# Separate completion signal for the softmax denominators, and a new order of routing steps in the vector engine's attention loop

A Trainium2 kernel in raw Bass, reviewed for correctness before it was run.

## The reference

~~~python
import numpy as np
import jax
import jax.numpy as jnp
def _softmax(x, axis=-1):
    return jax.nn.softmax(x, axis=axis)
def _gelu(x):
    return jax.nn.gelu(x, approximate=True)
def _silu(x):
    return jax.nn.silu(x)
def _sigmoid(x):
    return jax.nn.sigmoid(x)
def _layernorm(x, axis=-1, eps=1e-05):
    m = jnp.mean(x, axis=axis, keepdims=True)
    v = jnp.var(x, axis=axis, keepdims=True)
    return (x - m) / jnp.sqrt(v + eps)
def _scatter_add(tgt, idx, src, axis=0):
    return tgt.at[idx].add(src)
def _segment_sum(src, seg, n):
    return jax.ops.segment_sum(src, seg, n)
kernel_name = 'mk_flamingo_gated_d1_seqx_r8_32e749'
def setup_inputs(seed: int=0):
    np.random.seed(seed)
    _w = jnp.asarray
    def _rec_inputs():
        import jax
        import jax.numpy as jnp
        _rk = jax.random.key(seed)
        x = 7.22e-05 + 1 * jax.random.normal(jax.random.fold_in(_rk, 1), (16, 256, 128), jnp.float32)
        _lenS = 256 - jax.random.randint(jax.random.fold_in(_rk, 7), (16,), 0, max(1, 256 // 4) + 1, jnp.int32)
        _lenS2 = 64 - jax.random.randint(jax.random.fold_in(_rk, 8), (16,), 0, max(1, 64 // 4) + 1, jnp.int32)
        _ctx_1024P = jax.random.normal(jax.random.fold_in(_rk, 11), (16, 16, 128), jnp.float32)
        _ctx_1024c = jax.random.dirichlet(jax.random.fold_in(_rk, 511), 0.3 * jnp.ones((16,), jnp.float32), (16, 64))
        _ctx_1024t = jnp.einsum('bsk,bkd->bsd', _ctx_1024c, _ctx_1024P)
        _ctx_1024t = _ctx_1024t * jax.lax.rsqrt(jnp.mean(jnp.square(_ctx_1024t)) + 1e-12) * 0.953939
        ctx_1024 = 4.13588e-05 + 0.999923 * (_ctx_1024t + 0.3 * jax.random.normal(jax.random.fold_in(_rk, 611), (16, 64, 128), jnp.float32))
        _validS = jnp.arange(256)[None, :] < _lenS[:, None]
        _validS2 = jnp.arange(64)[None, :] < _lenS2[:, None]
        _causal = jnp.tril(jnp.ones((256, 256), dtype=bool))
        mask_1x1xSxS2_ik0 = jnp.where(jnp.broadcast_to(_validS2[0:1, None, None, :], (1, 1, 256, 64)), 0, 1).astype(jnp.int32)
        _g = jax.random.normal(jax.random.fold_in(_rk, 9001), (2, 1), jnp.float32)
        _g = jnp.sign(_g) * jnp.maximum(jnp.abs(_g), 1.0) + (_g == 0) * 1.0
        g_xattn = _g[0]
        g_ffn = _g[1]
        return (x, ctx_1024, mask_1x1xSxS2_ik0, g_xattn, g_ffn)
    x, ctx_1024, mask_1x1xSxS2_ik0, g_xattn, g_ffn = _rec_inputs()
    def _L0_xattn_setup():
        import jax, jax.numpy as jnp
        import numpy as np
        import math
        D_MODEL = 128
        N_HEADS = 16
        D_K = D_MODEL // N_HEADS
        B, S = (4, 256)
        key = jax.random.key(seed)
        ks = jax.random.split(key, 11)
        sc = 1.0 / math.sqrt(D_MODEL)
        inp = {'q': jax.random.normal(ks[0], (B, S, D_MODEL), jnp.float32), 'k': jax.random.normal(ks[1], (B, S, D_MODEL), jnp.float32), 'v': jax.random.normal(ks[2], (B, S, D_MODEL), jnp.float32), 'mask': jnp.tril(jnp.ones((S, S), jnp.int32))[None, None], 'wq': jax.random.normal(ks[3], (D_MODEL, D_MODEL), jnp.float32) * sc, 'bq': jnp.zeros((D_MODEL,), jnp.float32), 'wk': jax.random.normal(ks[4], (D_MODEL, D_MODEL), jnp.float32) * sc, 'bk': jnp.zeros((D_MODEL,), jnp.float32), 'wv': jax.random.normal(ks[5], (D_MODEL, D_MODEL), jnp.float32) * sc, 'bv': jnp.zeros((D_MODEL,), jnp.float32), 'wo': jax.random.normal(ks[6], (D_MODEL, D_MODEL), jnp.float32) * sc, 'bo': jnp.zeros((D_MODEL,), jnp.float32)}
        return inp
    _L0_xattn_all = _L0_xattn_setup()
    _L0_xattn_in = {k: v for k, v in _L0_xattn_all.items() if k in ('wq', 'bq', 'wk', 'bk', 'wv', 'bv', 'wo', 'bo')}
    del _L0_xattn_all
    def _L0_ffn_setup():
        import jax, jax.numpy as jnp
        import numpy as np
        DIM = 128
        HIDDEN = 512
        E = 8
        B, S = (2, 512)
        key = jax.random.key(seed)
        ks = jax.random.split(key, 8)
        sd = 1.0 / np.sqrt(DIM)
        sh = 1.0 / np.sqrt(HIDDEN)
        return {'x': jax.random.normal(ks[0], (B, S, DIM), dtype=jnp.float32), 'router_w': jax.random.uniform(ks[1], (DIM, E), jnp.float32, -sd, sd), 'router_b': jax.random.uniform(ks[2], (E,), jnp.float32, -sd, sd), 'w1': jax.random.uniform(ks[3], (E, DIM, 2 * HIDDEN), jnp.float32, -sd, sd), 'b1': jax.random.uniform(ks[4], (E, 2 * HIDDEN), jnp.float32, -sd, sd), 'w2': jax.random.uniform(ks[5], (E, HIDDEN, DIM), jnp.float32, -sh, sh), 'b2': jax.random.uniform(ks[6], (E, DIM), jnp.float32, -sh, sh)}
    _L0_ffn_all = _L0_ffn_setup()
    _L0_ffn_in = {k: v for k, v in _L0_ffn_all.items() if k in ('router_w', 'router_b', 'w1', 'b1', 'w2', 'b2')}
    del _L0_ffn_all
    return {'x': x, 'ctx_1024': ctx_1024, 'mask_1x1xSxS2_ik0': mask_1x1xSxS2_ik0, 'g_xattn': g_xattn, 'g_ffn': g_ffn, 'L0_xattn_wq': _L0_xattn_in['wq'], 'L0_xattn_bq': _L0_xattn_in['bq'], 'L0_xattn_wk': _L0_xattn_in['wk'], 'L0_xattn_bk': _L0_xattn_in['bk'], 'L0_xattn_wv': _L0_xattn_in['wv'], 'L0_xattn_bv': _L0_xattn_in['bv'], 'L0_xattn_wo': _L0_xattn_in['wo'], 'L0_xattn_bo': _L0_xattn_in['bo'], 'L0_ffn_router_w': _L0_ffn_in['router_w'], 'L0_ffn_router_b': _L0_ffn_in['router_b'], 'L0_ffn_w1': _L0_ffn_in['w1'], 'L0_ffn_b1': _L0_ffn_in['b1'], 'L0_ffn_w2': _L0_ffn_in['w2'], 'L0_ffn_b2': _L0_ffn_in['b2']}
def reference(x, ctx_1024, mask_1x1xSxS2_ik0, g_xattn, g_ffn, L0_xattn_wq, L0_xattn_bq, L0_xattn_wk, L0_xattn_bk, L0_xattn_wv, L0_xattn_bv, L0_xattn_wo, L0_xattn_bo, L0_ffn_router_w, L0_ffn_router_b, L0_ffn_w1, L0_ffn_b1, L0_ffn_w2, L0_ffn_b2):
    import jax
    import jax.numpy as jnp
    def _L0_xattn_ref(q, k, v, mask, wq, bq, wk, bk, wv, bv, wo, bo):
        import jax, jax.numpy as jnp
        import numpy as np
        import math
        D_MODEL = 128
        N_HEADS = 16
        D_K = D_MODEL // N_HEADS
        B, S = (4, 256)
        b = q.shape[0]
        def split_heads(x):
            return x.reshape(b, -1, N_HEADS, D_K).transpose(0, 2, 1, 3)
        qh = split_heads(q @ wq + bq)
        kh = split_heads(k @ wk + bk)
        vh = split_heads(v @ wv + bv)
        scores = jnp.einsum('bhqd,bhkd->bhqk', qh, kh) / math.sqrt(D_K)
        scores = jnp.where(mask == 0, jnp.float32(-1000000000.0), scores)
        attn = jax.nn.softmax(scores, axis=-1)
        ctx = jnp.einsum('bhqk,bhkd->bhqd', attn, vh)
        ctx = ctx.transpose(0, 2, 1, 3).reshape(b, -1, D_MODEL)
        return ctx @ wo + bo
    def _L0_ffn_ref(x, router_w, router_b, w1, b1, w2, b2):
        import jax, jax.numpy as jnp
        import numpy as np
        DIM = 128
        HIDDEN = 512
        E = 8
        B, S = (2, 512)
        logits = jnp.einsum('bsd,de->bse', x, router_w) + router_b
        probs = jax.nn.softmax(logits, axis=-1)
        top1 = jnp.argmax(probs, axis=-1)
        out = jnp.zeros_like(x)
        for i in range(E):
            h = jnp.einsum('bsd,df->bsf', x, w1[i]) + b1[i]
            a, g = jnp.split(h, 2, axis=-1)
            y = jnp.einsum('bsh,hd->bsd', a * jax.nn.sigmoid(g), w2[i]) + b2[i]
            out = out + jnp.where((top1 == i)[..., None], y, 0.0)
        return out
    x = x + jnp.tanh(g_xattn[0]) * _L0_xattn_ref(_layernorm(x, axis=-1), ctx_1024, ctx_1024, mask_1x1xSxS2_ik0, L0_xattn_wq, L0_xattn_bq, L0_xattn_wk, L0_xattn_bk, L0_xattn_wv, L0_xattn_bv, L0_xattn_wo, L0_xattn_bo)
    x = x + jnp.tanh(g_ffn[0]) * _L0_ffn_ref(_layernorm(x, axis=-1), L0_ffn_router_w, L0_ffn_router_b, L0_ffn_w1, L0_ffn_b1, L0_ffn_w2, L0_ffn_b2)
    return x
_drawn_inputs = setup_inputs
def setup_inputs(seed=0):
    import zlib
    import numpy as np
    out = dict(_drawn_inputs(seed))
    spreads = {'L0_xattn_bq': (0.0, 0.1),
     'L0_xattn_bk': (0.0, 0.8),
     'L0_xattn_bv': (0.0, 0.1),
     'L0_xattn_bo': (0.0, 0.1)}
    factors = {'L0_ffn_b1': 4.347}
    for name, (base, spread) in spreads.items():
        noise = np.random.default_rng([zlib.crc32(name.encode()), seed]).standard_normal(out[name].shape)
        drawn = base * np.exp(spread * noise) if base else spread * noise
        out[name] = jnp.asarray(drawn.astype(out[name].dtype))
    for name, factor in factors.items():
        out[name] = (out[name] * factor).astype(out[name].dtype)
    return out
~~~

## The kernel before

This version passed the check below.

Parts that the change does not touch are left out, as marked.

~~~python
from contextlib import ExitStack
import concourse.bass as bass
from concourse import mybir
ALU = mybir.AluOpType
ACT = mybir.ActivationFunctionType
AX = mybir.AxisListType
F32 = mybir.dt.float32
F32R = mybir.dt.float32r
BF16 = mybir.dt.bfloat16
I32 = mybir.dt.int32
P = 128
MASKED = -(2.0 ** 100)
def need(eng, sem, value):
    if isinstance(value, int) and value <= 0:
        return
    eng.wait_ge(sem, value)
def gated_xattn_moe(nc, x, ctx_in, mask, g_xattn, g_ffn, wq, bq, wk, bk, wv, bv, wo, bo,
                    router_w, router_b, w1, b1, w2, b2, out):
    B, S, D = x.shape
    C = ctx_in.shape[1]
    H = 16
    DK = D // H
    E = router_w.shape[1]
    F2 = w1.shape[2]
    F = F2 // 2
    FB = F // P
    TB = S // P
    T = B * TB
    N = B * S
    G = 4
    HG = H // G
    SLOT = P // G
    H2 = H // 2
    PAIRS = H // 2
    SCALE = float(DK) ** -0.5
    EPS = 1e-5
    CH = 4
    CT = T // CH
    NF = 4
    FP = NF // 2
    SG = 4
    KB = B // 2
    ROW = 2 * D + 8
    REGION = N + P
    FT = T + E - 1
    SPARE = FT - T
    ROWS = E * REGION + SPARE * P
    NO_TOKEN = 2 * N
    GT = 4 * TB
    GROUPS = [(0, 3), (3, 6), (6, 9), (9, 11), (11, 13), (13, 16)]
    LAST_GROUP = len(GROUPS) - 1
    EARLY = 3
    ET = GROUPS[EARLY][1] * TB
    T1 = (ET * P - E * (P - 1)) // P
    T2 = FT - T1
    routed_by = {}
    for n, (b0, b1_) in enumerate(GROUPS):
        for b in range(b0, b1_):
            routed_by[b] = n
    LATE = B - 4
    logits_at = {b: b + (3 if b < LATE else 2) for b in range(B)}
    choose_at = [logits_at[b_end - 1] for b0, b_end in GROUPS]
    place_at = [n + 1 for n in choose_at]
    choose_at[LAST_GROUP] = place_at[LAST_GROUP] = B + 9
    routed = nc.dram_tensor("routed_rows", (ROWS, ROW), F32, kind="Internal").ap()
    pad_block = routed[E * REGION:E * REGION + P, :].rearrange("(a b) r -> a (b r)", a=16)
    out_rows = out.rearrange("b s d -> (b s) d")
    with ExitStack() as stack:
        def sb(name, shape, dt=F32):
            return stack.enter_context(nc.sbuf_tensor("sb_" + name, shape, dt))
        def sem(name):
            return stack.enter_context(nc.semaphore(name))
# ... lines 73 to 156 left out
        NR = T1
# ... lines 158 to 163 left out
        fr = k4[:, :, :, :].rearrange("p b h c -> p (b h c)")[:, 0:NR * ROW].rearrange("p (k r) -> p k r", k=NR)
        q_flat = qT[:, :, :].rearrange("p b s -> p (b s)")
        sig = q_flat[:, 0:2 * F].rearrange("p (k f) -> p k f", k=2)
        hid = q_flat[:, 2 * F:4 * F].rearrange("p (k f) -> p k f", k=2)
        table = q_flat[0:1, 2048:2816]
        past = table[:, 0:T2 * E].rearrange("p (t e) -> p t e", e=E)
        jumps = table[:, 256:256 + T2 * E].rearrange("p (t e) -> p t e", e=E)
        count, part, full, cum, jump, cum2, jump2, step_e = (
            table[:, 512 + 8 * k:520 + 8 * k] for k in range(8))
        count_i = count.bitcast(I32)
        taken = table[:, 580:580 + E + 1]
        r_sum = table[:, 600:600 + T2]
        e_sum = table[:, 640:640 + T2]
        pT_flat = pT[:, :, :, :].rearrange("p q a s -> p q (a s)")
        pT_all = pT[:, :, :, :].rearrange("p q a s -> p (q a s)")
        kT = pT_all[:, B * C:2 * B * C].rearrange("p (b c) -> p b c", c=C)
        tile_i = pT_all[0:1, 0:T2 * E].bitcast(I32).rearrange("p (t e) -> p t e", e=E)
        ctx_flat = ctx_sb[:, :, :].rearrange("p a d -> p (a d)")
        tile_0 = ctx_flat[0:1, 0:T2 * E].rearrange("p (t e) -> p t e", e=E)
        def bank(name, n=1):
            return stack.enter_context(nc.psum_tensor("ps_" + name, [P, n * 512], F32))
        psA = bank("A", 2)
        psB = [bank(f"B{g}") for g in range(G)]
        psO = bank("O")
        psY = bank("Y")
        shift_parts = shift[:, :, :].rearrange("p t (g x) -> p t g x", g=G)
        tops = top[:, :, :, :].rearrange("p a t (g h) -> p a t g h", g=G)
        psY16 = psY[:, :].bitcast(BF16)
        psM16 = psB[3][:, :].bitcast(BF16)
        ctx_sem, mask_sem, wk_sem, wv_sem, wqk_sem, w_in, w_big = (
            sem(n) for n in ("ctx_sem", "mask_sem", "wk_sem", "wv_sem", "wqk_sem", "w_in", "w_big"))
        x_in = [sem(f"x_in{c}") for c in range(CH)]
        const_pool, const_dve = sem("const_pool"), sem("const_dve")
        pads_in = sem("pads_in")
        ctx_psum, ctx_evac, ctx_evac1, shift_zero, mask_dve, mask_psum, mask_evac = (
            sem(n) for n in ("ctx_psum", "ctx_evac", "ctx_evac1", "shift_zero", "mask_dve", "mask_psum", "mask_evac"))
        k_psum, k_evac, k4_ready, k8_act, k8_dve = (
            sem(n) for n in ("k_psum", "k_evac", "k4_ready", "k8_act", "k8_dve"))
        one_ready, qm_pool = sem("one_ready"), sem("qm_pool")
        v_psum, v_ready, v_zero, wv_swapped = sem("v_psum"), sem("v_ready"), sem("v_zero"), sem("wv_swapped")
        tanh_done, bv_ready, bo_psum, bo_sum, bo_ready, b1_turned, b1_ready, b2_ready = (
            sem(n) for n in ("tanh_done", "bv_ready", "bo_psum", "bo_sum", "bo_ready", "b1_turned", "b1_ready", "b2_ready"))
        stats_done, rstd_ready, xh_dve, xh_act = (sem(n) for n in ("stats_done", "rstd_ready", "xh_dve", "xh_act"))
        rstd_step, rstd2_step = sem("rstd_step"), sem("rstd2_step")
        t_psum, t_evac, q_psum, q_ready, qm_ready = (
            sem(n) for n in ("t_psum", "t_evac", "q_psum", "q_ready", "qm_ready"))
        a_psum, a_max, shift_hi, shift_ready, shift_psum, sm_ready = (
            sem(n) for n in ("a_psum", "a_max", "shift_hi", "shift_ready", "shift_psum", "sm_ready"))
        b_psum, p_ready, pv_done, inv_ready, o_ready = (
            sem(n) for n in ("b_psum", "p_ready", "pv_done", "inv_ready", "o_ready"))
        wo_psum, xb_ready, x2_ready, st2_done, mv2_ready, rstd2_ready, h_ready = (
            sem(n) for n in ("wo_psum", "xb_ready", "x2_ready", "st2_done", "mv2_ready", "rstd2_ready", "h_ready"))
        sigmoid_set = sem("sigmoid_set")
        t2_psum, t2_evac, lg_psum, lg_ready = (sem(n) for n in ("t2_psum", "t2_evac", "lg_psum", "lg_ready"))
        route_dve, onehot_ready, rank_psum, rank_read, region_ready, pos_ready, scattered = (
            sem(n) for n in ("route_dve", "onehot_ready", "rank_psum", "rank_read", "region_ready", "pos_ready", "scattered"))
        table_dve, table1_ready, table_ready, pad_ready, padded = (
            sem(n) for n in ("table_dve", "table1_ready", "table_ready", "pad_ready", "padded"))
        scattered1, w1_act = sem("scattered1"), sem("w1_act")
        row_in = [sem(f"row_in{k}") for k in range(NR)]
        stored = [sem(f"stored{k}") for k in range(NR)]
        fo_ready = [sem(f"fo_ready{k}") for k in range(NR)]
        fx_psum, fx_ready, w1_ready, g_psum, a_psum2, sig_ready, hid_ready, y_psum, res_ready = (
            sem(n) for n in ("fx_psum", "fx_ready", "w1_ready", "g_psum", "a_psum2", "sig_ready", "hid_ready", "y_psum",
                             "res_ready"))
        W_IN = 8 * 16
        W_PARTS = 4
        W_BIG = (2 * W_PARTS + 1) * 16
        IDENT = 2
        CONSTANTS = 14
        FIRST = -1
        def streamed(b):
            return NF <= b < B
        def turned_by(b):
            return FP + b - NF + 1
        def in_pair(b):
            return b // 2 + 1 if b < NF else turned_by(b)
        def up_bank(k):
            return (psA[:, 0:512], psB[3][:, :])[k]
        def gate_bank(k):
            return (psA[:, 512:1024], psB[2][:, :])[k]
        def turn2_bank(b):
            return psB[1] if b < B - 2 else psB[0]
        def rank_bank(n):
            return psB[2] if n < LAST_GROUP else psB[0]
        def has(b):
            return 0 <= b < B
        block = stack.enter_context(nc.Block())
        @block.sync
        def _(sp):
            sp.dma_start(ctx_sb[:, :, :], ctx_in.rearrange("(a b) k d -> (b k) a d", b=2)).then_inc(ctx_sem, 16)
            sp.dma_start(w_k[:, :], wk).then_inc(wk_sem, 16)
            xv = x.rearrange("b (t p) d -> p (b t) d", p=P)
            for c in range(CH):
                sp.dma_start(xr[:, c * CT:(c + 1) * CT, 0:D], xv[:, c * CT:(c + 1) * CT, :]).then_inc(x_in[c], 16)
                if c == 0:
                    sp.dma_start(w_v[:, :], wv).then_inc(wv_sem, 16)
            sp.dma_start(gates[:, 0:1], g_xattn.rearrange("(o n) -> o n", o=1).to_broadcast([P, 1])).then_inc(w_in, 16)
# ... lines 262 to 300 left out
        def _(pool):
# ... lines 302 to 365 left out
            for i in range(0, B):
                room = 3 if i in (B - 4, B - 3) else 2
                if i < B - 1 and sent < ready:
                    pool.wait_ge(b_psum, G * (i + 1))
                    scatter(sent)
                    sent += 1
                    room -= 1
                if 0 < i < B - 1:
                    rstd_2(i - 1)
                for n, (b0, b_end) in enumerate(GROUPS):
                    if place_at[n] == i and n <= EARLY:
                        ready = b_end * TB
                if i == B - 1:
                    pool.wait_ge(p_ready, G * (B - 1) + 1)
                while sent < ready and room:
                    scatter(sent)
                    sent += 1
# ... lines 383 to 419 left out
            for t in range(FT):
# ... lines 421 to 431 left out
                else:
                    store(kept)
                    kept += 1
                    if t % 3 == 2 and t > 11 and kept < t:
                        store(kept)
                        kept += 1
# ... lines 438 to 441 left out
        def _(act):
# ... lines 443 to 515 left out
            def exps(i):
                need(act, pv_done, i)
                if i == 0:
                    act.wait_ge(k4_ready, 2 * HG)
                    act.wait_ge(k8_dve, H2)
                for g in range(G):
                    act.wait_ge(b_psum, G * i + g + 1)
                    act.activation(pT[:, g, :, :].rearrange("p a s -> p (a s)"), psB[g][:, :], ACT.Exp, scale=SCALE)\
                        .then_inc(p_ready, 1)
            def norm2(b):
                par = b % 2
# ... lines 527 to 543 left out
            def shifts(b):
                act.wait_ge(shift_psum, b + 1)
                need(act, b_psum, G * (b - 1))
                act.activation(sm[:, b % 2, :], psY16[:, 0:S], ACT.Copy).then_inc(sm_ready, 1)
            for i in range(FIRST, B - 1):
                if has(i):
                    exps(i)
                if has(i - 3) and logits_at[i - 3] == i:
                    logits_out(i - 3)
                if streamed(i + 3):
# ... lines 554 to 556 left out
                if streamed(i + 4):
                    rows_out(i + 4)
                if has(i - 2) and logits_at[i - 2] == i:
                    logits_out(i - 2)
                if has(i - 1):
# ... lines 562 to 618 left out
        def _(dve):
# ... lines 620 to 665 left out
            def normalize(j):
                dve.wait_ge(rstd_ready, 2 * j + 1)
                for k in range(0, 4, 2):
                    t = 4 * j + k
                    dve.tensor_scalar(xh[:, j % 2, k, :], xr[:, t, 0:D], mv1[:, t, 0:1], rstd1[:, t:t + 1],
                                      ALU.subtract, ALU.mult).then_inc(xh_dve, 1)
            def keys4(c, h):
                dve.wait_ge(k_evac, c + 1)
                dve.tensor_scalar(k4[:, KB * c:KB * c + KB, h, :], kT[:, KB * c:KB * c + KB, :], head4[:, h:h + 1], None,
                                  ALU.mult).then_inc(k4_ready, 1)
            def keys8(c, h):
                dve.wait_ge(k_evac, c + 1)
                dve.tensor_scalar(k8[:, KB * c:KB * c + KB, h, :], kT[:, KB * c:KB * c + KB, :], head8[:, h:h + 1], None,
                                  ALU.mult).then_inc(k8_dve, 1)
            statistics(0)
            dve.wait_ge(wv_sem, 16)
            for k in range(2):
                dve.tensor_copy(w_vp[:, :].rearrange("p (g k r) -> p g k r", k=2, r=16)[:, :, k, :],
                                w_v[:, :].rearrange("p (g k r) -> p g k r", k=2, r=16)[:, :, 1 - k, :])\
                    .then_inc(wv_swapped, 1)
            statistics(1)
            dve.wait_ge(mask_psum, 1)
            dve.tensor_copy(maskT[:, :], psM16[:, 0:S]).then_inc(mask_evac, 1)
            for h in range(HG, H2):
                keys8(0, h)
            normalize(0)
            statistics(2)
            keys4(0, 0)
            keys4(0, 1)
            normalize(1)
            keys4(0, 2)
            keys4(0, 3)
            dve.tensor_copy(tile_0[:, :, :], tile_i[:, :, :]).then_inc(const_dve, 1)
            queries(0)
            keys4(1, 0)
            def biases():
                dve.wait_ge(w_in, W_IN)
                dve.tensor_copy(b_vb[:, :], b_v[:, 0:1].to_broadcast([P, P])).then_inc(bv_ready, 1)
            def output_bias():
                dve.wait_ge(bo_psum, 1)
                dve.tensor_tensor(bo_g[:, :], psO[:, P:2 * P], b_o[:, :], ALU.add).then_inc(bo_sum, 1)
                dve.tensor_copy(b1T[:, :, :].rearrange("p e k -> p (e k)"), psO[:, 0:E * F2 // P])\
                    .then_inc(b1_ready, 1)
                dve.wait_ge(bo_sum, 1)
                dve.wait_ge(tanh_done, 1)
                dve.tensor_scalar(bo_g[:, :], bo_g[:, :], tanh_g[:, 0:1], None, ALU.mult).then_inc(bo_ready, 1)
            dve.wait_ge(const_dve, 12)
            def invert(b):
                dve.wait_ge(pv_done, b + 1)
                need(dve, o_ready, b)
                dve.reciprocal(inv[:, :], psO[:, S:2 * S]).then_inc(inv_ready, 1)
                dve.wait_ge(inv_ready, b + 1)
                need(dve, wo_psum, b)
                dve.tensor_tensor(oT[:, :], psO[:, 0:S], inv[:, :], ALU.mult).then_inc(o_ready, 1)
            def maximum(b, t):
                dve.wait_ge(a_psum, TB * b + t + 1)
                dve.tensor_reduce(top[:, b % 2, t, :], psA[:, :].rearrange("p (h k) -> p h k", k=C), AX.X,
                                  ALU.max).then_inc(a_max, 1)
            def add_residual(b):
                dve.wait_ge(wo_psum, b + 1)
                dve.wait_ge(xb_ready, b + 1)
                dve.scalar_tensor_tensor(out=xr[:, TB * b:TB * (b + 1), 0:D],
                                         in0=psY[:, 0:S].rearrange("p (t d) -> p t d", d=D),
                                         scalar=tanh_g[:, 0:1], in1=xr[:, TB * b:TB * (b + 1), 0:D],
                                         op0=ALU.mult, op1=ALU.add).then_inc(x2_ready, 1)
            def statistics2(b):
                dve.wait_ge(x2_ready, b + 1)
                for k in range(TB):
                    dve.bn_stats(st2[:, k, :], xr[:, TB * b + k, 0:D]).then_inc(st2_done, 1)
            def moments2(b):
                dve.wait_ge(st2_done, TB * (b + 1))
                need(dve, rstd2_ready, 2 * (b - 1))
                for k in range(TB):
                    dve.bn_aggr(mv2[:, b % 2, k, :], st2[:, k, :]).then_inc(mv2_ready, 1)
            def shift_high(b):
                dve.wait_ge(a_max, TB * (b + 1))
                need(dve, shift_psum, b)
                if b == 0:
                    dve.wait_ge(shift_zero, 1)
                dve.tensor_scalar(shift_parts[:, :, :, 0:HG], tops[:, b % 2, :, :, :], -1.0, None, ALU.mult)\
                    .then_inc(shift_hi, 1)
            def shift_low(b):
                dve.wait_ge(shift_hi, b + 1)
                dve.scalar_tensor_tensor(out=shift_parts[:, :, :, HG:2 * HG], in0=tops[:, b % 2, :, :, :], scalar=-1.0,
                                         in1=shift_parts[:, :, :, 0:HG], op0=ALU.mult, op1=ALU.subtract)\
                    .then_inc(shift_ready, 1)
            def choose(n):
                b0, b_end = GROUPS[n]
                t0, t1 = b0 * TB, b_end * TB
                nt = t1 - t0
                r = 7 * n
                dve.wait_ge(lg_ready, b_end)
                dve.tensor_tensor(lg[:, 0:nt, :], lg_raw[:, t0:t1, :], b_r[:, None, :].to_broadcast([P, nt, E]), ALU.add)\
                    .then_inc(route_dve, 1)
                dve.wait_ge(route_dve, r + 1)
                dve.tensor_reduce(lmax[:, 0:nt], lg[:, 0:nt, :], AX.X, ALU.max).then_inc(route_dve, 1)
                dve.wait_ge(route_dve, r + 2)
                dve.tensor_tensor(leq[:, 0:nt, :], lg[:, 0:nt, :], lmax[:, 0:nt, None].to_broadcast([P, nt, E]),
                                  ALU.is_equal).then_inc(route_dve, 1)
                dve.wait_ge(route_dve, r + 3)
                dve.tensor_tensor(lrev[:, 0:nt, :], leq[:, 0:nt, :], rev_expert[:, None, :].to_broadcast([P, nt, E]),
                                  ALU.mult).then_inc(route_dve, 1)
                dve.wait_ge(route_dve, r + 4)
                dve.tensor_reduce(lbest[:, 0:nt], lrev[:, 0:nt, :], AX.X, ALU.max).then_inc(route_dve, 1)
                dve.wait_ge(route_dve, r + 5)
                dve.tensor_tensor(onehot[:, t0:t1, :], lrev[:, 0:nt, :], lbest[:, 0:nt, None].to_broadcast([P, nt, E]),
                                  ALU.is_equal).then_inc(onehot_ready, 1)
            def place(n):
                b0, b_end = GROUPS[n]
                t0, t1 = b0 * TB, b_end * TB
                nt = t1 - t0
                r = 7 * n
                dve.wait_ge(rank_psum, n + 1)
                need(dve, region_ready, n)
                dve.tensor_tensor(slot[:, 0:nt, :], rank_bank(n)[:, 0:nt * E].rearrange("p (t e) -> p t e", e=E),
                                  region0[:, None, :].to_broadcast([P, nt, E]), ALU.add).then_inc(route_dve, 1)
                dve.wait_ge(route_dve, r + 6)
                dve.tensor_tensor(region0[:, :], rank_bank(n)[:, nt * E:(nt + 1) * E], region0[:, :], ALU.add)\
                    .then_inc(region_ready, 1)
                dve.tensor_tensor(slot1[:, 0:nt, :], slot[:, 0:nt, :], onehot[:, t0:t1, :], ALU.mult).then_inc(route_dve, 1)
                dve.wait_ge(route_dve, r + 7)
                with nc.allow_low_precision(reason="row numbers: integers below 2**24"):
                    dve.tensor_reduce(pos[:, t0:t1], slot1[:, 0:nt, :], AX.X, ALU.add).then_inc(pos_ready, 1)
            for i in range(FIRST, B - 1):
                if has(i - 1):
                    invert(i - 1)
                if has(i + 1):
                    maximum(i + 1, 0)
                if i == FIRST:
                    queries(1)
                    biases()
                if i == 0:
                    output_bias()
                    statistics(3)
                if has(i - 1):
                    add_residual(i - 1)
                    statistics2(i - 1)
                    moments2(i - 1)
                for n, (b0, b_end) in enumerate(GROUPS):
                    if place_at[n] == i:
                        place(n)
                if has(i + 1):
                    maximum(i + 1, 1)
                if has(i + 1):
                    shift_high(i + 1)
                    shift_low(i + 1)
                if i == FIRST:
                    for h in range(1, HG):
                        keys4(1, h)
                    for h in range(HG, H2):
                        keys8(1, h)
                if 0 <= i < 4:
                    statistics(4 + i)
                for n, (b0, b_end) in enumerate(GROUPS):
                    if choose_at[n] == i:
                        choose(n)
            chain = [0]
            def link(ins):
                chain[0] += 1
                ins.then_inc(table_dve, 1)
                dve.wait_ge(table_dve, chain[0])
            def first_table():
                link(dve.tensor_tensor(count_i, region0[0:1, :], region_first[0:1, :], ALU.subtract))
                link(dve.tensor_scalar(count_i, count_i, -P, None, ALU.bitwise_and))
                link(dve.tensor_copy(full, count_i))
                link(dve.tensor_tensor_scan(cum, full, zero_e[:, :], 0.0, ALU.add, ALU.add))
                link(dve.tensor_scalar(jump, full, -1.0, float(REGION), ALU.mult, ALU.add))
                link(dve.tensor_tensor(past[:, 0:T1, :], tile_0[:, 0:T1, :], cum[:, None, :].to_broadcast([1, T1, E]), ALU.is_ge))
                link(dve.tensor_tensor(jumps[:, 0:T1, :], past[:, 0:T1, :], jump[:, None, :].to_broadcast([1, T1, E]), ALU.mult))
                with nc.allow_low_precision(reason="expert numbers: integers below 8"):
                    dve.tensor_reduce(tile_expert[:, 0:T1], past[:, 0:T1, :], AX.X, ALU.add).then_inc(table1_ready, 1)
                link(dve.tensor_reduce(r_sum[:, 0:T1], jumps[:, 0:T1, :], AX.X, ALU.add))
                dve.tensor_tensor(tile_row[:, 0:T1], tile_0[:, 0:T1, 0], r_sum[:, 0:T1], ALU.add).then_inc(table1_ready, 1)
            def tiles_taken():
                link(dve.tensor_tensor(part, full, cum, ALU.subtract))
                link(dve.tensor_scalar(part, part, float(T1 * P), 0.0, ALU.add, ALU.max))
                dve.memset(taken[:, E:E + 1], 0.0).then_inc(table_dve, 1)
                chain[0] += 1
                link(dve.tensor_tensor(taken[:, 0:E], part, full, ALU.min))
                link(dve.tensor_tensor(step_e, taken[:, 1:E + 1], taken[:, 0:E], ALU.subtract))
                link(dve.tensor_scalar(step_e, step_e, float(REGION), None, ALU.add))
            def tiles_left():
                link(dve.scalar_tensor_tensor(out=count_i, in0=region0[0:1, :], scalar=float(P - 1), in1=region_first[0:1, :],
                                              op0=ALU.add, op1=ALU.subtract))
                link(dve.tensor_scalar(count_i, count_i, -P, None, ALU.bitwise_and))
                link(dve.tensor_tensor(full, count_i, taken[:, 0:E], ALU.subtract))
                link(dve.tensor_tensor_scan(cum2, full, zero_e[:, :], 0.0, ALU.add, ALU.add))
                link(dve.tensor_tensor(jump2, step_e, full, ALU.subtract))
            def second_table():
                link(dve.tensor_tensor(past[:, :, :], tile_0[:, :, :], cum2[:, None, :].to_broadcast([1, T2, E]), ALU.is_ge))
                link(dve.tensor_tensor(jumps[:, :, :], past[:, :, :], jump2[:, None, :].to_broadcast([1, T2, E]), ALU.mult))
                link(dve.tensor_reduce(e_sum, past[:, :, :], AX.X, ALU.add))
            def second_rows():
                link(dve.tensor_reduce(r_sum, jumps[:, :, :], AX.X, ALU.add))
                dve.tensor_scalar(tile_expert[:, T1:FT], e_sum, float(E - 1), None, ALU.min).then_inc(table_ready, 1)
                dve.scalar_tensor_tensor(out=tile_row[:, T1:FT], in0=r_sum, scalar=taken[:, 0:1], in1=tile_0[:, :, 0],
                                         op0=ALU.add, op1=ALU.add).then_inc(table_ready, 1)
            def expert(t):
                return dve.value_load(tile_expert[0:1, t:t + 1], min_val=0, max_val=E - 1)
            def weights(t, e):
                k = t % 2
                f0 = F if t < T1 else 0
                need(dve, a_psum2, t - 1)
# ... lines 869 to 896 left out
            moments2(B - 2)
            place(LAST_GROUP - 1)
            invert(B - 1)
            gate(0)
            coming = expert(2)
            for t in range(FT):
# ... lines 903 to 915 left out
                if t == 4:
                    choose(LAST_GROUP)
                if t == 5:
                    place(LAST_GROUP)
                    dve.wait_ge(region_ready, LAST_GROUP + 1)
                    dve.tensor_copy(pad_i[:, :], region0[0:1, :]).then_inc(pad_ready, 1)
# ... lines 922 to 929 left out
        def _(pe):
# ... lines 931 to 975 left out
            def turn_rows(b):
                pe.wait_ge(xh_act, 2 * turned_by(b))
                pe.wait_ge(p_ready, G * (b - 4) + 2)
                for k in range(TB):
                    last = pe.transpose(psB[1][:, S + k * P:S + (k + 1) * P], xh[:, b % 2, k, :], ident[:, :])
                last.then_inc(t_psum, 1)
            def project_rows(b):
                pe.wait_ge(t_evac, turned_by(b))
                pe.wait_ge(p_ready, G * (b - 3) + 1)
                pe.matmul(psB[0][:, S:2 * S], w_q[:, :], turned[:, b % 2, 0:S], start=True, stop=True).then_inc(q_psum, 1)
            def maxima(b, t):
# ... lines 987 to 1004 left out
            def scores(b):
                need(pe, p_ready, G * b)
                need(pe, lg_ready, sum(at < b for at in logits_at.values()))
                need(pe, t2_evac, b - 2)
                need(pe, region_ready, sum(at < b for at in place_at))
                if b == 0:
                    pe.wait_ge(v_ready, 8)
# ... lines 1012 to 1028 left out
            def subtract_maxima(b):
                pe.wait_ge(sm_ready, b + 1)
                for k in range(2):
                    for g in range(G):
# ... lines 1033 to 1035 left out
                        if k == 1:
                            last.then_inc(b_psum, 1)
            def values(b, c):
                pe.wait_ge(p_ready, G * (b + 1))
                need(pe, o_ready, b)
                if b == 0:
                    pe.wait_ge(one_ready, 5)
# ... lines 1043 to 1051 left out
            def output(b):
                pe.wait_ge(o_ready, b + 1)
                need(pe, sm_ready, min(b + 2, B))
                if b == B - 1:
# ... lines 1056 to 1059 left out
            def turn2(b):
                pe.wait_ge(h_ready, TB * (b + 1))
                need(pe, p_ready, min(G * (b + 2) + 2, G * B))
                if b >= B - 2:
                    pe.wait_ge(lg_ready, b)
# ... lines 1065 to 1067 left out
            def logits(b):
                pe.wait_ge(t2_evac, b + 1)
                need(pe, p_ready, min(G * logits_at[b] + 1, G * B))
                need(pe, lg_ready, b)
                for k in range(TB):
# ... lines 1073 to 1075 left out
            def ranks(n):
                b0, b_end = GROUPS[n]
                t0, t1 = b0 * TB, b_end * TB
                nt = t1 - t0
                pe.wait_ge(onehot_ready, n + 1)
                need(pe, region_ready, n)
                need(pe, p_ready, min(G * place_at[n] + 3, G * B))
                if n == LAST_GROUP:
                    pe.wait_ge(lg_ready, B)
                pe.matmul(rank_bank(n)[:, 0:nt * E], before[:, :], onehot[:, t0:t1, :], start=True, stop=False,
                          skip_group_check=True)
                for k in range(nt):
                    w = nt - k
                    last = pe.matmul(rank_bank(n)[:, (k + 1) * E:(nt + 1) * E], ones_b[:, :],
                                     onehot[:, t0 + k:t0 + k + 1, :].to_broadcast([P, w, E]), start=False, stop=(k == nt - 1),
                                     skip_group_check=True)
                last.then_inc(rank_psum, 1)
            def shifts(b):
                pe.wait_ge(shift_ready, b + 1)
                need(pe, x2_ready, b - 1)
                for t in range(TB):
                    last = pe.transpose(psY16[:, t * P:(t + 1) * P], shift[:, t, :], identb[:, :])
                last.then_inc(shift_psum, 1)
            def spins(n, into):
                for k in range(n):
                    pe.matmul(into[:, 0:512], identb[:, :], identb[:, None, :].to_broadcast([P, 4, P]), start=True, stop=True)
            pe.wait_ge(wqk_sem, 32)
            turn_in(0)
            project_values(0)
            project(0)
            turn_in(1)
            project_values(1)
            project_values(2)
            pe.wait_ge(mask_evac, 1)
            pe.wait_ge(k_evac, 2)
            maxima(0, 0)
            project(1)
            project_values(3)
            pe.wait_ge(const_dve, 12)
            pe.wait_ge(const_pool, CONSTANTS)
            for i in range(FIRST, B):
                if has(i):
                    subtract_maxima(i)
                if has(i - 1):
                    output(i - 1)
                if has(i - 3) and logits_at[i - 3] == i:
                    logits(i - 3)
                if streamed(i + 3):
                    project_rows(i + 3)
                if has(i - 2):
                    turn2(i - 2)
                if streamed(i + 4):
                    turn_rows(i + 4)
                if has(i + 1):
                    maxima(i + 1, 1)
                for n, (b0, b_end) in enumerate(GROUPS):
                    if place_at[n] == i:
                        ranks(n)
                if has(i):
                    values(i, 1)
                    values(i, 0).then_inc(pv_done, 1)
                if has(i - 2) and logits_at[i - 2] == i:
                    logits(i - 2)
                if has(i + 1):
                    scores(i + 1)
                    masks(i + 1)
                    shifts(i + 1)
                if i == FIRST:
                    biases()
                if has(i + 2):
                    maxima(i + 2, 0)
            pe.wait_ge(table1_ready, 2)
            pe.wait_ge(w_big, W_BIG)
            def turn(t):
                j = t % NR
                pe.wait_ge(row_in[j], 16 * (t // NR + 1))
                need(pe, fx_ready, t)
                if t == 0:
                    pe.wait_ge(t2_evac, B - 2)
                pe.transpose(psB[1][:, 0:P], fr[:, j, D:2 * D], ident[:, :]).then_inc(fx_psum, 1)
            def up(t):
                k = t % 2
                pe.wait_ge(fx_ready, t + 1)
                pe.wait_ge(w1_ready, t + 1)
                pe.wait_ge(w1_act, min(t + 1, T1))
                need(pe, hid_ready, FB * (t - 1))
                if t == 0:
                    pe.wait_ge(a_max, TB * B)
                if t == 1:
                    pe.wait_ge(region_ready, LAST_GROUP)
                for c, done in ((1, g_psum), (0, a_psum2)):
                    for f in range(FB):
                        o = c * F + f * P
                        last = pe.matmul((up_bank, gate_bank)[c](k)[:, f * P:(f + 1) * P], w_1s[:, k, o:o + P], fxT[:, k, :], start=True, stop=True)
                    last.then_inc(done, 1)
            def down(t):
                k = t % 2
                e = pe.value_load(tile_expert[0:1, t:t + 1], min_val=0, max_val=E - 1)
                if t == 0:
                    pe.wait_ge(o_ready, B)
                if t == 1:
                    pe.wait_ge(x2_ready, B)
                if t >= 2:
                    pe.wait_ge(fo_ready[(t - 2) % NR], (t - 2) // NR + 1)
                for f in range(FB):
                    pe.wait_ge(hid_ready, FB * t + f + 1)
                    last = pe.matmul((psO, psY)[k][:, 0:D], hid[:, k, f * P:(f + 1) * P],
                                     w_2[:, bass.ds(e, 1), f:f + 1, :], start=(f == 0), stop=(f == FB - 1))
# ... lines 1184 to 1209 left out
_INS = ['x', 'ctx_1024', 'mask_1x1xSxS2_ik0', 'g_xattn', 'g_ffn', 'L0_xattn_wq', 'L0_xattn_bq', 'L0_xattn_wk',
        'L0_xattn_bk', 'L0_xattn_wv', 'L0_xattn_bv', 'L0_xattn_wo', 'L0_xattn_bo', 'L0_ffn_router_w',
        'L0_ffn_router_b', 'L0_ffn_w1', 'L0_ffn_b1', 'L0_ffn_w2', 'L0_ffn_b2']
def kernel(**inputs):
# ... lines 1214 to 1219 left out
    for name in _INS:
        a = _np.ascontiguousarray(inputs[name])
        arrays[f"in_{name}_dram"] = a
        args.append(nc.dram_tensor(f"in_{name}_dram", a.shape, _mybir.dt.from_np(a.dtype), kind="ExternalInput").ap())
    shape = inputs['x'].shape
    out = nc.dram_tensor("out_0_dram", shape, _mybir.dt.float32, kind="ExternalOutput").ap()
# ... lines 1226 to 1229 left out
~~~

## The change

The change lets the vector engine start each batch's softmax reciprocal as soon as the denominator matmuls are done, while the tensor engine still multiplies probabilities by values. A new semaphore `den_done` marks the first half, and `pv_done` still guards the final multiply. In the same loop, expert choice for the earlier groups moves ahead of the second maximum, and rank placement moves behind the shift computation. The aim is to take routing work and reciprocals off the critical path between batches.

~~~diff
--- before.py
+++ after.py
@@ -208,10 +208,10 @@
         t_psum, t_evac, q_psum, q_ready, qm_ready = (
             sem(n) for n in ("t_psum", "t_evac", "q_psum", "q_ready", "qm_ready"))
         a_psum, a_max, shift_hi, shift_ready, shift_psum, sm_ready = (
             sem(n) for n in ("a_psum", "a_max", "shift_hi", "shift_ready", "shift_psum", "sm_ready"))
-        b_psum, p_ready, pv_done, inv_ready, o_ready = (
-            sem(n) for n in ("b_psum", "p_ready", "pv_done", "inv_ready", "o_ready"))
+        b_psum, p_ready, den_done, pv_done, inv_ready, o_ready = (
+            sem(n) for n in ("b_psum", "p_ready", "den_done", "pv_done", "inv_ready", "o_ready"))
         wo_psum, xb_ready, x2_ready, st2_done, mv2_ready, rstd2_ready, h_ready = (
             sem(n) for n in ("wo_psum", "xb_ready", "x2_ready", "st2_done", "mv2_ready", "rstd2_ready", "h_ready"))
         sigmoid_set = sem("sigmoid_set")
         t2_psum, t2_evac, lg_psum, lg_ready = (sem(n) for n in ("t2_psum", "t2_evac", "lg_psum", "lg_ready"))
@@ -710,12 +710,13 @@
                 dve.wait_ge(tanh_done, 1)
                 dve.tensor_scalar(bo_g[:, :], bo_g[:, :], tanh_g[:, 0:1], None, ALU.mult).then_inc(bo_ready, 1)
             dve.wait_ge(const_dve, 12)
             def invert(b):
-                dve.wait_ge(pv_done, b + 1)
+                dve.wait_ge(den_done, b + 1)
                 need(dve, o_ready, b)
                 dve.reciprocal(inv[:, :], psO[:, S:2 * S]).then_inc(inv_ready, 1)
                 dve.wait_ge(inv_ready, b + 1)
+                dve.wait_ge(pv_done, b + 1)
                 need(dve, wo_psum, b)
                 dve.tensor_tensor(oT[:, :], psO[:, 0:S], inv[:, :], ALU.mult).then_inc(o_ready, 1)
             def maximum(b, t):
                 dve.wait_ge(a_psum, TB * b + t + 1)
@@ -801,24 +802,27 @@
                     add_residual(i - 1)
                     statistics2(i - 1)
                     moments2(i - 1)
                 for n, (b0, b_end) in enumerate(GROUPS):
-                    if place_at[n] == i:
-                        place(n)
+                    if choose_at[n] == i and b_end <= LATE:
+                        choose(n)
                 if has(i + 1):
                     maximum(i + 1, 1)
                 if has(i + 1):
                     shift_high(i + 1)
                     shift_low(i + 1)
+                for n, (b0, b_end) in enumerate(GROUPS):
+                    if place_at[n] == i:
+                        place(n)
                 if i == FIRST:
                     for h in range(1, HG):
                         keys4(1, h)
                     for h in range(HG, H2):
                         keys8(1, h)
                 if 0 <= i < 4:
                     statistics(4 + i)
                 for n, (b0, b_end) in enumerate(GROUPS):
-                    if choose_at[n] == i:
+                    if choose_at[n] == i and b_end > LATE:
                         choose(n)
             chain = [0]
             def link(ins):
                 chain[0] += 1
@@ -1131,9 +1135,9 @@
                 for n, (b0, b_end) in enumerate(GROUPS):
                     if place_at[n] == i:
                         ranks(n)
                 if has(i):
-                    values(i, 1)
+                    values(i, 1).then_inc(den_done, 1)
                     values(i, 0).then_inc(pv_done, 1)
                 if has(i - 2) and logits_at[i - 2] == i:
                     logits(i - 2)
                 if has(i + 1):
~~~

## The check

The check is the build for the chip, then a run in the instruction-level simulator with its race detector on. The run must end, and the outputs must be finite and agree with the reference within bounds. The ways it can end:

A. it passes
B. a data race: two accesses to the same memory (SBUF, PSUM or DRAM) that nothing orders, a PSUM bank conflict among them
C. a semaphore race: a wait that different increments can meet, or an increment or clear that is not ordered with a wait and can change what the wait sees
D. deadlock or hang: instructions wait on each other for ever, whether the build finds the cycle, the simulator stops, or the run times out
E. NaN or inf turns up in an output or on the way
F. wrong values: finite, but they differ from the reference by more than the check allows
G. a read of memory that was never written or still holds another tile's data, or an access out of bounds
H. the build refuses the kernel: no space, an operand or instruction that the hardware rules do not allow, or a check of the builder such as low-precision accumulation
I. the chip stops the program with an error

## The review, before the run

**Least trusted: bank `psO`.**
- `psO = bank("O")` has shape `[P, 512]` in F32, which is 2 KiB per partition, so it is exactly one PSUM bank. With S = 256, the numerators `psO[:, 0:S]` and denominators `psO[:, S:2 * S]` are two halves of that bank on the same partitions.
- Before, `invert(b)` waited on `pv_done`, raised by the last matmul of `values(i, 0)`. PE had therefore left the bank before DVE read it.
- Now `values(i, 1).then_inc(den_done, 1)` releases `dve.reciprocal(inv[:, :], psO[:, S:2 * S])`, and PE goes straight on to `values(i, 0)`, which writes the other half.
- `dve.wait_ge(pv_done, b + 1)` comes only after the reciprocal. PE's `need(pe, o_ready, b)` concerns the previous batch. Nothing orders the reciprocal's read against the matmuls of `values(b, 0)`.
- No byte is shared. The Trainium skill's PSUM page, however, makes bank × quadrant the unit: a TensorE write beside a VectorE read collides even at disjoint columns.
- The overlap is the purpose of the change. A 256-column PSUM reciprocal takes a few hundred nanoseconds, and PE's next instructions are the value matmuls. Nearly any of the 16 batches can hit it.
- One doubt remains. The old kernel writes `psB[0][:, S:2 * S]` in `project_rows(i + 3)` right after `logits(i - 3)`, which appears to use the same bank. ACT reads the logits later, and the visible code has no wait between the two. Either a left-out line orders them, or ACT's four exponentials keep them apart in time, or the detector looks only at bytes.

**`den_done` and `pv_done` counts.** Each rises once per batch, 16 in all. `invert(b)` waits for `b + 1` on both, and only PE increments them. `exps` still uses `pv_done`, which still follows both halves, so reuse of `pT` is safe.

**`inv` and the next batch.** The reciprocal waits for `o_ready` ≥ b, so the earlier multiply has finished with `inv`. `values(b+1, 1)` waits for `o_ready` ≥ b+1, so the denominators are not overwritten early.

**Routing counts.**
- `choose_at` is [5, 8, 11, 13, 14, 25] and `place_at` is [6, 9, 12, 14, 15, 25].
- `route_dve` expects choose(n), place(n), choose(n+1), with 7 increments per group.
- Groups 0 to 3 have `b_end` 3, 6, 9 and 11, all ≤ LATE = 12, so they move early. None shares an iteration with a place.
- At i = 14, place(3) precedes choose(4), because `b_end` = 13 keeps choose(4) at the end. The order holds.

**Deadlock by the early choose.** `choose(n)` waits for `lg_ready`, raised by ACT after `exps(i)`. That needs PE's `subtract_maxima(i)`, `output(i-1)` and `logits(i-3)`. Their DVE inputs are the shifts of the previous iteration and `invert(i-1)`, both already issued. None needs `maximum(i+1, 1)`.

**Deadlock by the late place.** PE's `ranks(n)` follows `maxima(i+1, 1)`, so `place` already depended on it. `shift_high(i+1)` needs `shift_psum` ≥ i+1, from the previous PE iteration. `scores(i+1)` waits for `region_ready`, but the shifts ahead of `place` do not need those scores. There is no cycle.

**Scratch tiles.** `lg`, `leq`, `lrev`, `slot` and `slot1` stay on DVE in the same alternating order, with the same waits. `psB[2]` is not rewritten until `region_ready`.

**Build.** The change adds one semaphore, for about 140 in all. `values` already returned an instruction for `.then_inc`. There are no new shapes or dtypes.

**Numerics.** The arithmetic is unchanged. A `start=True` in the value group clears written-bits and not the finished denominators, and the old order already did this.

Chances: A 0.36, B 0.56, C 0.01, D 0.03, E 0.01, F 0.01, G 0.01, H 0.005, I 0.005.

Forecast: B

## The result

The version failed with a data race.

~~~text
PsumBankConflict: PSUM bank conflict (core 0): DVE READ(ps_O) and the earlier PE WRITE(ps_O) both use PSUM bank 6, partitions 0-31, and nothing orders them: the earlier instruction is PE instruction #93 and engine DVE is only synchronized with PE instructions through #88. Two engines may not access one 2048-byte PSUM bank within the same 32-partition quadrant at the same time, reads included and whether or not their bytes overlap (here partitions 0-31 on PE and 0-127 on DVE): the bank is one single-ported RAM per partition and the hardware does not arbitrate. On trn2 the NEFF runs to completion and NRT reports TRAINIUM_NC_ERROR_TYPE_PSUM_COLLISION (NRT_EXEC_COMPLETED_WITH_ERR, code 1004), a colliding read can return corrupted data and a colliding Activation or DVE write is mostly dropped; measured for every pairing of a PE write, an Activation read or write and a DVE read or write in one block, clean across quadrants and across banks. Order the two with a semaphore wait, or put them on different banks. (neuron-cc's scheduler fences such pairs, in a pass concourse does not run; Tile serializes the accesses to each PSUM bank.)
Prior Instruction I-7923 :  PE Matmult out=[dt.float32@ps_O_set:[[512, 32], [1, 256]]] in=[dt.float32@sb_pT_set+256:[[2048, 128], [1, 256]], dt.float32@sb_v_st_set:[[4096, 128], [1, 32]]] start_tensor_calc=False stop_tensor_calc=True tile_size=(128, 32) tile_position=(0, 0) 
Current Instruction I-4669 : DVE Reciprocal wait:S[den_done]>=1 out=[dt.float32@sb_inv_set:[[256, 128], [1, 256]]] in=[dt.float32@ps_O_set+256:[[512, 128], [1, 256]]]  update:S[inv_ready]++1
~~~

## The repair

A later version passed the same check. Against the failing version:

~~~diff
--- before.py
+++ after.py
@@ -203,20 +203,20 @@
         v_psum, v_ready, v_zero, wv_swapped = sem("v_psum"), sem("v_ready"), sem("v_zero"), sem("wv_swapped")
         tanh_done, bv_ready, bo_psum, bo_sum, bo_ready, b1_turned, b1_ready, b2_ready = (
             sem(n) for n in ("tanh_done", "bv_ready", "bo_psum", "bo_sum", "bo_ready", "b1_turned", "b1_ready", "b2_ready"))
         stats_done, rstd_ready, xh_dve, xh_act = (sem(n) for n in ("stats_done", "rstd_ready", "xh_dve", "xh_act"))
         rstd_step, rstd2_step = sem("rstd_step"), sem("rstd2_step")
         t_psum, t_evac, q_psum, q_ready, qm_ready = (
             sem(n) for n in ("t_psum", "t_evac", "q_psum", "q_ready", "qm_ready"))
         a_psum, a_max, shift_hi, shift_ready, shift_psum, sm_ready = (
             sem(n) for n in ("a_psum", "a_max", "shift_hi", "shift_ready", "shift_psum", "sm_ready"))
-        b_psum, p_ready, den_done, pv_done, inv_ready, o_ready = (
-            sem(n) for n in ("b_psum", "p_ready", "den_done", "pv_done", "inv_ready", "o_ready"))
+        b_psum, p_ready, pv_done, inv_ready, o_ready = (
+            sem(n) for n in ("b_psum", "p_ready", "pv_done", "inv_ready", "o_ready"))
         wo_psum, xb_ready, x2_ready, st2_done, mv2_ready, rstd2_ready, h_ready = (
             sem(n) for n in ("wo_psum", "xb_ready", "x2_ready", "st2_done", "mv2_ready", "rstd2_ready", "h_ready"))
         sigmoid_set = sem("sigmoid_set")
         t2_psum, t2_evac, lg_psum, lg_ready = (sem(n) for n in ("t2_psum", "t2_evac", "lg_psum", "lg_ready"))
         route_dve, onehot_ready, rank_psum, rank_read, region_ready, pos_ready, scattered = (
             sem(n) for n in ("route_dve", "onehot_ready", "rank_psum", "rank_read", "region_ready", "pos_ready", "scattered"))
         table_dve, table1_ready, table_ready, pad_ready, padded = (
             sem(n) for n in ("table_dve", "table1_ready", "table_ready", "pad_ready", "padded"))
         scattered1, w1_act = sem("scattered1"), sem("w1_act")
@@ -705,23 +705,22 @@
                 dve.wait_ge(bo_psum, 1)
                 dve.tensor_tensor(bo_g[:, :], psO[:, P:2 * P], b_o[:, :], ALU.add).then_inc(bo_sum, 1)
                 dve.tensor_copy(b1T[:, :, :].rearrange("p e k -> p (e k)"), psO[:, 0:E * F2 // P])\
                     .then_inc(b1_ready, 1)
                 dve.wait_ge(bo_sum, 1)
                 dve.wait_ge(tanh_done, 1)
                 dve.tensor_scalar(bo_g[:, :], bo_g[:, :], tanh_g[:, 0:1], None, ALU.mult).then_inc(bo_ready, 1)
             dve.wait_ge(const_dve, 12)
             def invert(b):
-                dve.wait_ge(den_done, b + 1)
+                dve.wait_ge(pv_done, b + 1)
                 need(dve, o_ready, b)
                 dve.reciprocal(inv[:, :], psO[:, S:2 * S]).then_inc(inv_ready, 1)
                 dve.wait_ge(inv_ready, b + 1)
-                dve.wait_ge(pv_done, b + 1)
                 need(dve, wo_psum, b)
                 dve.tensor_tensor(oT[:, :], psO[:, 0:S], inv[:, :], ALU.mult).then_inc(o_ready, 1)
             def maximum(b, t):
                 dve.wait_ge(a_psum, TB * b + t + 1)
                 dve.tensor_reduce(top[:, b % 2, t, :], psA[:, :].rearrange("p (h k) -> p h k", k=C), AX.X,
                                   ALU.max).then_inc(a_max, 1)
             def add_residual(b):
                 dve.wait_ge(wo_psum, b + 1)
                 dve.wait_ge(xb_ready, b + 1)
@@ -1130,19 +1129,19 @@
                     turn2(i - 2)
                 if streamed(i + 4):
                     turn_rows(i + 4)
                 if has(i + 1):
                     maxima(i + 1, 1)
                 for n, (b0, b_end) in enumerate(GROUPS):
                     if place_at[n] == i:
                         ranks(n)
                 if has(i):
-                    values(i, 1).then_inc(den_done, 1)
+                    values(i, 1)
                     values(i, 0).then_inc(pv_done, 1)
                 if has(i - 2) and logits_at[i - 2] == i:
                     logits(i - 2)
                 if has(i + 1):
                     scores(i + 1)
                     masks(i + 1)
                     shifts(i + 1)
                 if i == FIRST:
                     biases()
~~~

## Which parts matter

Each of these was run through the same check:

- only the part of the repair at lines 714 to 714 (from `dve.wait_ge(den_done, b + 1)`) of the failing version: passed the check
- only the part of the repair at lines 718 to 718 (from `dve.wait_ge(pv_done, b + 1)`) of the failing version: failed with a data race, as before
- only the part of the repair at lines 1139 to 1139 (from `values(i, 1).then_inc(den_done, 1)`) of the failing version: deadlocked ("DeadlockException: Deadlock detected! / simulate(): machine quiescent with 11 timeline(s) still parked — deadlock: /   core 0 I-2184: parked on SemWait { wait: SyncWait { sync_type: semaphore, id: 148, ant_name: Some("q_psum"), wait_mode: sem_ge_imm, wait_value: Some(3), wait_reg: None }, receive_overhead_ns: 8 }")

## Why

**The fault.** `psO = bank("O")` has shape `[P, 512]` in F32, which is 2048 bytes per partition and so exactly one PSUM bank. With S = 256, the numerators are `psO[:, 0:S]` and the denominators are `psO[:, S:2 * S]`. They are two halves of one bank on the same partitions.

The failing version signals between the halves with `values(i, 1).then_inc(den_done, 1)`. PE then goes on to `values(i, 0).then_inc(pv_done, 1)`, which writes the other half. On DVE, `dve.wait_ge(den_done, b + 1)` releases `dve.reciprocal(inv[:, :], psO[:, S:2 * S])`. The added `dve.wait_ge(pv_done, b + 1)` stands after that reciprocal, so it orders only the multiply.

**The message.** The reciprocal carries `wait:S[den_done]>=1`. The wait value is b + 1, so this is `invert(0)`, the first batch. Its input is `ps_O_set+256`, 256 columns wide: the denominators.

The PE write is `ps_O_set:[[512, 32], [1, 256]]`: columns 0 to 255 on 32 partitions, the numerators. The bytes are disjoint but the bank is shared on partitions 0-31. DVE is ordered after PE instructions through #88, and the write is #93. It therefore belongs to the half that `den_done` does not cover. That #88 is the last denominator matmul is an inference, because the matmul loop of `values` is left out.

**What repairs it.** Line 714 alone, with `den_done` replaced by `pv_done` before the reciprocal, passed the check. `pv_done` follows the last numerator matmul, and the Trainium skill's TensorE page states that matmuls complete in program order, so both halves are done by then. PE's next write to the bank waits for `need(pe, o_ready, b)`, and `o_ready` is raised by the multiply after the reciprocal. Between the `values` matmuls and the reads in `invert`, the bank therefore has one user at a time. This cures the fault, and it gives up the overlap of reciprocal and value matmuls.

Line 718 alone, which drops the later `pv_done` wait, failed with the same race. That wait is too late to protect the reciprocal; once line 714 is repaired it is merely redundant.

Line 1139 alone deadlocked, because it removes the only increment of `den_done` while line 714 still waits for it:
- DVE calls `invert(0)` in trip i = 1 and stops at `den_done` ≥ 1, so `o_ready` stays at 0.
- PE has issued `values(0, 1)` and `values(0, 0)` in trip i = 0. In trip i = 1, `output(0)` waits for `o_ready` ≥ 1.
- `project_rows(4)` stands behind `output(0)` in that trip. `in_pair(4)` is 3, which fits the printed wait on `q_psum` for 3.

The excerpt names one parked wait and no engine, so these three steps are a reading of the code.

**What has nothing to do with it.** The moved `choose` and `place` calls are not in the repair and remain in the passing version. Removing the `den_done` semaphore and its increment is cleanup after line 714.

A separate bank for the denominators would keep the overlap, but psA takes two banks, psB four, psO one and psY one: all eight are in use. Such a layout was not run.

**Not settled.** The report names one conflict, so whether later batches also collide is not shown. Whether `logits` shares `psB[0]` with `project_rows`, and if so why the check accepts it, is not shown either. Byte-only checking is not the reason here, since the message applies the rule "whether or not their bytes overlap".

## On a chip

It can do harm on a chip when the reciprocal and the numerator matmuls overlap in time, which this code invites. The Trainium skill's PSUM page measured a TensorE write beside a VectorE read of one bank and quadrant, disjoint columns included: the run ends with status 1004 and the colliding reads mostly return wrong data, which here would put wrong reciprocals into `inv`. How often the overlap would occur in this kernel was not measured.

## The review in hindsight

The review forecast B and named the bank, both instructions and the missing order. The deciding step was to size the tensor: "it is exactly one PSUM bank". It then asked what orders the reciprocal against `values(b, 0)` and did not stop at "No byte is shared". It also saw that the `pv_done` wait comes only after the reciprocal.

Its 0.36 for a pass rested on a doubt about `psB[0]`, with three possible explanations. One of them, "the detector looks only at bytes", is contradicted by the tool message. The message faults accesses that "nothing orders", which speaks against separation in time alone; whether a left-out line orders them stays open.

Its finding that the moved routing calls are safe agrees with the runs: those calls stayed in the version that passed.

## What to carry to other kernels

When one completion signal is split so that a reader can start earlier, list what the producer still reads or writes after the early signal and compare PSUM banks and quadrants, not byte ranges. The unit is bank × 32-partition quadrant, so one column half of a bank cannot be handed to another engine while the first engine still works in the other half on the same partitions. Check that the wait for the full result stands before the first access to the bank, not only before the access that needs the remaining bytes. When backing such a split out, change the wait before or together with the increment: removing the increment alone deadlocked here.
